# A change to a kernel

A Trainium2 kernel in raw Bass. Each change is traced through the code before it is run; then its result is given, and at the end why.

## The inputs

From the reference program:

~~~python
kernel_name = 'mk_seq_preln_d1_jaxref_r4_3eaa76'
~~~

The reference program's inputs, by name, type and shape:

~~~text
L0_attn_x: float32 [8, 1024, 256]
L0_attn_Win0: float32 [768, 256]
L0_attn_bin0: float32 [768]
L0_attn_Wout0: float32 [256, 256]
L0_attn_bout0: float32 [256]
L0_attn_Win1: float32 [768, 256]
L0_attn_bin1: float32 [768]
L0_attn_Wout1: float32 [256, 256]
L0_attn_bout1: float32 [256]
L0_attn_Win2: float32 [768, 256]
L0_attn_bin2: float32 [768]
L0_attn_Wout2: float32 [256, 256]
L0_attn_bout2: float32 [256]
L0_ffn_routing_W: float32 [8, 256]
L0_ffn_expert_bias: float32 [8]
L0_ffn_sW1: float32 [256, 128]
L0_ffn_sb1: float32 [128]
L0_ffn_sW2: float32 [128, 256]
L0_ffn_sb2: float32 [256]
L0_ffn_rW1: float32 [8, 256, 128]
L0_ffn_rb1: float32 [8, 128]
L0_ffn_rW2: float32 [8, 128, 256]
L0_ffn_rb2: float32 [8, 256]
~~~

## The kernel

This version passes the check below. Parts that the changes do not touch are left out, as marked.

~~~python
from contextlib import ExitStack
import concourse.bass as bass
from concourse import mybir
from concourse.alu_op_type import AluOpType as ALU
F32 = mybir.dt.float32
F32R = mybir.dt.float32r
U32 = mybir.dt.uint32
ACT = mybir.ActivationFunctionType
AX_X = mybir.AxisListType.X
P = 128
BANK = 512
LN_EPS = 1e-5
OVERLAP = 64
SENTINEL = -3.0e38
EXP_TANH = "exp_and_others"
W_STEP, W_NORM, W_SMAX, W_DENSE, W_STACK, W_LEVEL = (1, 1, 1.5), 3, (0.3, 1, 1.5), 0.5, 12, 5
LAG = 2
LOG1P_TERMS = (13, 11, 9, 7, 5, 3)
class Level:
    def __init__(self, width, out_len):
        self.width = width
        self.stride = width - OVERLAP
        self.windows = -(-out_len // width)
        self.out_len = out_len
        self.tokens = (self.windows - 1) * self.stride + width
        self.ktiles = width // P
        self.heads_per_item = BANK // width
        self.items = 4 // self.heads_per_item
        self.per_unit = BANK // width
        self.units = [list(range(u, min(u + self.per_unit, self.windows)))
                      for u in range(0, self.windows, self.per_unit)]
        self.vtiles = self.windows * self.ktiles
    def queries(self, w):
        return min(self.width, self.out_len - w * self.width)
    def unit_len(self, u):
        return sum(self.queries(w) for w in self.units[u])
    def steps(self, u):
        return [(w, kt) for w in self.units[u] for kt in range(self.ktiles)]
    def key_chunks(self):
        return [(c, min(BANK, self.tokens - c)) for c in range(0, self.tokens, BANK)]
def make_levels(seq, width0, n):
    widths = [width0 << i for i in range(n)]
    out_len, levels = seq, []
    for w in reversed(widths):
        lev = Level(w, out_len)
        levels.append(lev)
        out_len = lev.tokens
    return levels[::-1]
def attention_plan(levels, out_tiles):
    plan = [("T1", kt) for kt in range(2)] + [("HOOK", 1)]
    for l, lev in enumerate(levels):
        for hg in range(2):
            for c in range(len(lev.key_chunks())):
                plan += [("K", l, hg, c), ("HOOK", W_DENSE)]
        for u in range(2):
            for hg in range(2):
                plan += [("Q", l, hg, u), ("HOOK", W_DENSE)]
        for v in range(0, lev.vtiles, 2):
            plan += [("V", l, v), ("HOOK", W_DENSE)]
        plan.append(("HOOK", W_STACK))
        if l == len(levels) - 1:
            plan.append(("L1",))
        def smax(n):
            return [[("S", l, n, j, i) for i in range(lev.items)] for j in range(len(lev.steps(n // 2)))]
        def probs(n):
            return [[("ST", l, n, j, i) for i in range(lev.items)] for j in range(len(lev.steps(n // 2)))]
        for j, items in enumerate(smax(0)):
            plan += items
            plan.append(("HOOK", W_SMAX[l]))
        for j, items in enumerate(smax(1)):
            plan += items
            if j == 0:
                plan.append(("MT", l, 0))
            plan.append(("HOOK", W_SMAX[l]))
        owed = []
        for n in range(4):
            ahead = smax(n + 2) if n < 2 else []
            for j, items in enumerate(probs(n)):
                if j < len(ahead):
                    for a, s in zip(items, ahead[j]):
                        plan += [a, s]
                else:
                    plan += items
                plan += owed
                owed = [("PV", l, n, j)]
                if j == len(lev.steps(n // 2)) - 1:
                    owed.append(("NORM", l, n))
                if j == 0 and n < 3:
                    plan.append(("MT", l, n + 1))
                plan.append(("HOOK", W_NORM if n and j == 0 else W_STEP[l]))
                if l == len(levels) - 1 and n == 1:
                    plan += {0: [("L1a",)], 2: [("L1b",)]}.get(j, [])
        plan += owed
        plan.append(("HOOK", W_LEVEL))
    for t in range(0, out_tiles, 2):
        plan.append(("OP", t))
    return plan
def expert_plan(groups, pairs):
    plan = [("F1", 0), ("FN", 0), ("T2", 0), ("LG", 0), ("LT", 0), ("TP", 0), ("CW", 0), ("GAP", 0), ("CT", 0)]
    for g in range(groups):
        more = g + 1 < groups
# ... lines 102 to 111 left out
COST = dict(F1=0, FN=0, T2=0.5, LG=0.7, LT=0.2, TP=0, CW=0, GAP=0, CT=0.3, W1=1.6, W2=4)
LATENCY = {("F1", "FN"): 2, ("FN", "T2"): 1.5, ("T2", "LG"): 2, ("LG", "LT"): 1.5, ("LT", "TP"): 1,
           ("CW", "GAP"): 4, ("GAP", "CT"): 4, ("GAP", "W2"): 0, ("CT", "W1"): 2, ("W1", "W1"): 1,
           ("W1", "W2"): 2.5, ("TP", "CW"): 0.5}
def place_tasks(tasks, hooks):
    scale = sum(COST[t[0]] for t in tasks) / sum(hooks)
    def price(room, some):
        load = sum(COST[t[0]] for t in some)
        stall = sum(LATENCY.get((a[0], c[0]), 0) for a, c in zip(some, some[1:]))
        return (load - room * scale) ** 2 + 2.0 * stall
# ... lines 122 to 125 left out
        for i, (v, _) in best.items():
# ... lines 127 to 135 left out
        out_.append([t for t in tasks[i:j] if t[0] != "GAP"])
        j = i
    return out_[::-1]
def merged(attn, at_hook):
    steps, k = [], 0
    for op in attn:
        if op[0] == "HOOK":
            steps += [("expert", task, n == len(at_hook[k]) - 1) for n, task in enumerate(at_hook[k])]
            steps.append(("hook",))
            k += 1
        else:
            steps.append(("attention", op))
    return steps
def late(steps, kinds, pace, lag):
    steps, i = list(steps), 0
    while i < len(steps):
# ... lines 152 to 161 left out
def block_kernel(nc, x, winT, wout0, wout1, woutT, bins, bouts, wrT, ebias,
                 sw1, sb1, sw2, sb2, rw1, rb1T, rw2, rb2, out):
    B, L, D = x.shape
    H, E = rb1T.shape
    HEADS, DH = 8, 32
    SCALE = float(DH) ** -0.5
    KD = D // P
    TT = L // P
    E1 = E + 1
    C3 = 3 * E1
    GT = 2
    G = TT // GT
    GN = GT * P
    PAIRS = (E1 + 1) // 2
    levels = make_levels(L, 128, 3)
    assert KD == 2 and HEADS == 8 and H == P and all(len(v.units) == 2 for v in levels)
    LT0 = levels[0].tokens // P
    attn = attention_plan(levels, TT)
    tasks = expert_plan(G, PAIRS)
    experts = [task for task in tasks if task[0] != "GAP"]
    steps = merged(attn, place_tasks(tasks, [op[1] for op in attn if op[0] == "HOOK"]))
    vector_steps = late(steps, ("W1", "W2", "T2"), ("K", "Q", "S"), LAG)
    sync_steps = late(steps, ("W2",), (), 1)
    A_KINDS = ("T1", "K", "Q", "V", "S", "MT", "OP")
    a_items = [op for op in attn if op[0] in A_KINDS]
    a_index = {op: i for i, op in enumerate(a_items)}
    NA = len(a_items)
    a_by_act = [op for op in a_items if op[0] == "V"]
    a_by_dve = [op for op in a_items if op[0] != "V"]
    a_act_no = {op: i + 1 for i, op in enumerate(a_by_act)}
    a_dve_no = {op: i + 1 for i, op in enumerate(a_by_dve)}
    hi_ops = [op for op in a_items if op[0] in ("T1", "K", "Q")]
    hi_no = {op: i + 1 for i, op in enumerate(hi_ops)}
    st_items = [op for op in attn if op[0] == "ST"]
    st_no = {op: i + 1 for i, op in enumerate(st_items)}
    NST = len(st_items)
    pv_ops = [op for op in attn if op[0] == "PV"]
    pv_no = {op: i + 1 for i, op in enumerate(pv_ops)}
    NPV = len(pv_ops)
    norm_no = {op: i + 1 for i, op in enumerate([op for op in attn if op[0] == "NORM"])}
    NN = len(norm_no)
    mt_no = {op: i + 1 for i, op in enumerate([op for op in attn if op[0] == "MT"])}
    NM = len(mt_no)
    f_items = []
    for op in experts:
        if op[0] in ("T2", "LG", "LT", "CT", "W2"):
            f_items.append(op)
        if op[0] == "W1":
            f_items += [("CB",) + op[1:], op]
    f_index = {op: i for i, op in enumerate(f_items)}
    NF = len(f_items)
    f_act_no = {op: i + 1 for i, op in enumerate([op for op in f_items if op[0] in ("LG", "CB")])}
    f_dve_no = {op: i + 1 for i, op in enumerate([op for op in f_items if op[0] not in ("LG", "CB")])}
    NFA, NFD = len(f_act_no), len(f_dve_no)
    assert NA % 2 == 0 and NST % 2 == 0 and NPV % 2 == 0 and NF % 2 == 0
    STACK = 12 * 16
    NL = len(levels)
    MAXPOS = max(v.windows * v.width for v in levels)
    MAXTOK = max(v.tokens for v in levels)
    with ExitStack() as ctx:
        def sb(name, shape, dt=F32):
            return ctx.enter_context(nc.sbuf_tensor(name, shape, dt))
        def sem(name):
            return ctx.enter_context(nc.semaphore(name))
# ... lines 226 to 246 left out
        kpack = sb("kpack", [P, 2, 2, MAXPOS])
        qpack = sb("qpack", [P, 2, 2, 2, BANK])
        kst = sb("kst", [98, HEADS, MAXTOK], F32R)
        qst = sb("qst", [98, 2, HEADS, BANK], F32R)
        v_sb = sb("v_sb", [P, 8, D])
# ... lines 252 to 262 left out
        half = sb("half", [P, GT, E])
# ... lines 264 to 269 left out
        nm_hi = rows[32:48, 0:P]
        nm_lo = rows[32:48, P:2 * P]
# ... lines 272 to 287 left out
        ones_b = ones[:, :]
        def bank(name):
            return ctx.enter_context(nc.psum_tensor(name, [P, BANK], F32))
# ... lines 291 to 293 left out
        o_bank, sum_bank = bank("o"), bank("sum")
# ... lines 295 to 299 left out
        a_act = sem("a_act")
        a_dve = sem("a_dve")
        hi_done = sem("hi_done")
        st_ready = sem("st_ready")
        exp_done = sem("exp_done")
        pv_done = sem("pv_done")
        rinv_c = sem("rinv_c")
        on_done = sem("on_done")
        on_hi = sem("on_hi")
        on_lo = sem("on_lo")
        nmh_done = sem("nmh_done")
        stack_k, stack_q = sem("stack_k"), sem("stack_q")
        rows_in = sem("rows_in")
        xln_in, xres_in = sem("xln_in"), sem("xres_in")
        xb_done = sem("xb_done")
        bn1, ag1, rs1_add, rs1_pow, xn1 = sem("bn1"), sem("ag1"), sem("rs1_add"), sem("rs1_pow"), sem("xn1")
        f_ready, f_act, f_dve = sem("f_ready"), sem("f_act"), sem("f_dve")
        bn2, ag2, rs2_add, rs2_pow, xn2_done = sem("bn2"), sem("ag2"), sem("rs2_add"), sem("rs2_pow"), sem("xn2_done")
        x2hi_done = sem("x2hi_done")
        top_c = sem("top_c")
        mask_done = sem("mask_done")
# ... lines 321 to 327 left out
        N_SP = len(LOG1P_TERMS) + 7
        N_TOP = 2 + 1 + 2
        def wait(eng, s, b, per_batch, n, apart=False):
            v = b * per_batch + n
            if not isinstance(v, int) or v > 0:
                eng.wait_ge(s, v)
            if apart and not isinstance(v, int):
                eng.sem_inc(passed, 1)
        def streams(engine_loop, body):
            body(0, None)
            body(1, 0)
            with engine_loop(2, B - 1) as i:
                body(i, i - 1)
            body(B - 1, B - 2)
            body(None, B - 1)
        def walk(steps, attn_op, expert_op, ba, bf):
            if isinstance(ba, int) and ba == 0:
                for op in (("L1",), ("L1a",), ("L1b",)):
                    attn_op(op, 0)
            for step in steps:
                if step[0] == "expert" and bf is not None:
                    expert_op(step[1], bf)
                if step[0] == "attention" and ba is not None:
# ... lines 351 to 353 left out
                    elif not (isinstance(ba, int) and ba == B - 1):
                        attn_op(op, ba + 1)
        def spread(col, n):
            return bass.AP(tensor=col.tensor, offset=col.offset, ap=[col.ap[0], [0, n]])
        def heads_of(l, i):
            n = levels[l].heads_per_item
            return range(i * n, (i + 1) * n)
# ... lines 361 to 376 left out
        N_W = 0
# ... lines 378 to 409 left out
        ALL_LOADS = 16 * len(loads)
        @block.sync
        def _(sp_):
            for dst, src in loads:
                sp_.dma_start(dst, src).then_inc(s_w, 16)
            sp_.wait_ge(s_b2, 2)
            sp_.dma_start(b2_st[0:2 * E1, :].bitcast(F32), b2_hi[0:2 * E1, :]).then_inc(s_b2, 16)
            sp_.dma_start(b2_st[2 * E1:C3, :].bitcast(F32), b2_lo[2 * E1:C3, :]).then_inc(s_b2, 16)
            def attn_op(op, b):
                kind = op[0]
                if kind == "L1":
                    wait(sp_, a_ready, b, NA, 2 - NA)
                    sp_.dma_start(xln[:, :, :], x[b][0:LT0 * P].rearrange("(t p) d -> p t d", p=P))\
                        .then_inc(xln_in, 16)
                if op == ("S", NL - 1, 1, 0, 0):
                    wait(sp_, stack_k, b, NL * STACK, NL * STACK)
                    sp_.dma_start(xres[:, :, :], x[b].rearrange("(t p) d -> p t d", p=P)).then_inc(xres_in, 16)
                if kind == "K" and op == [o for o in a_items if o[0] == "K" and o[1] == op[1]][-1]:
                    wait(sp_, a_dve, b, len(a_by_dve), a_dve_no[op])
                    n = levels[op[1]].tokens
                    for r, part in enumerate((0, 0, 1)):
                        for g in range(4):
                            sp_.dma_start(kst[32 * r:32 * r + 32, g:8:4, 0:n].bitcast(F32),
                                          kpack[32 * g:32 * g + 32, part, :, 0:n]).then_inc(stack_k, 16)
                if kind == "Q" and op == [o for o in a_items if o[0] == "Q" and o[1] == op[1]][-1]:
                    wait(sp_, a_dve, b, len(a_by_dve), a_dve_no[op])
                    for r, part in enumerate((0, 1, 0)):
                        for g in range(4):
                            sp_.dma_start(
                                qst[32 * r:32 * r + 32, :, :, :].bitcast(F32)
                                .rearrange("p u h q -> p (u h) q")[:, g:16:4, :],
                                qpack[32 * g:32 * g + 32, part, :, :, :].rearrange("p u b q -> p (u b) q")).then_inc(stack_q, 16)
                if kind == "MT":
                    _, l, n = op
                    u, hg = n // 2, n % 2
                    wait(sp_, a_dve, b, len(a_by_dve), a_dve_no[op])
                    for r, src in ((96, nm_hi), (97, nm_lo)):
                        dst = qst[r:r + 1, u, 4 * hg:4 * hg + 4, :]
                        sp_.dma_start(dst.bitcast(F32), src).then_inc(rows_in, 16)
            def expert_op(op, b):
                if op[0] == "W2" and op[2] == GT - 1:
                    g = op[1]
                    wait(sp_, f_dve, b, NFD, f_dve_no[op])
                    sp_.dma_start(out[b].rearrange("(t p) d -> p t d", p=P)[:, g * GT:(g + 1) * GT, :],
                                  x1[:, g * GT:(g + 1) * GT, :]).then_inc(out_done, 16)
            streams(sp_.Fori, lambda ba, bf: walk(sync_steps, attn_op, expert_op, ba, bf))
            sp_.wait_ge(out_done, 16 * B * G)
        @block.gpsimd
        def _(pool):
# ... lines 459 to 461 left out
            gp.memset(mhalf[:, :], -0.5).then_inc(s_prep_pool, 1)
            gp.memset(half[:, :, :], 0.5).then_inc(s_prep_pool, 1)
            gp.memset(mone[:, :], -1.0).then_inc(s_prep_pool, 1)
            gp.memset(lgp[:, :, :], SENTINEL).then_inc(s_prep_pool, 1)
# ... lines 466 to 482 left out
            def attn_op(op, b):
                if op == ("L1a",):
                    wait(pool, ag1, b, LT0, LT0, apart=True)
                    gp.tensor_scalar(rs1[:, :], mv1[:, :, 1], LN_EPS, None, ALU.add).then_inc(rs1_add, 1)
                    wait(pool, rs1_add, b, 1, 1)
                    gp.tensor_tensor(rs1[:, :], rs1[:, :], mhalf[:, 0:LT0], ALU.pow).then_inc(rs1_pow, 1)
                if op == ("NORM", NL - 1, 0):
                    wait(pool, xres_in, b, 16, 16)
                    if isinstance(b, int) and b == 0:
                        pool.wait_ge(s_prep_dve, N_DVE_PREP)
                    gp.tensor_tensor(xres[:, :, :], xres[:, :, :],
                                     bass.AP(tensor=brow[:, :].tensor, offset=brow[:, :].offset,
                                             ap=[brow[:, :].ap[0], [0, TT], [1, D]]),
                                     ALU.add).then_inc(xb_done, 1)
                if op[0] == "NORM":
                    _, l, n = op
                    u, hg = n // 2, n % 2
                    cu = levels[l].unit_len(u)
                    wait(pool, on_hi, b, NN, norm_no[op])
                    gp.tensor_tensor(xt_lo[:, hg, u * BANK:u * BANK + cu], o_n[:, 0:cu],
                                     xt_hi[:, hg, u * BANK:u * BANK + cu].bitcast(F32), ALU.subtract)\
                        .then_inc(on_lo, 1)
            def expert_op(op, b):
                g = op[1]
                if op[0] == "F1":
                    wait(pool, ag2, b, G * GT, (g + 1) * GT, apart=True)
                    gp.tensor_scalar(rs2[:, :], mv2[:, :, 1], LN_EPS, None, ALU.add).then_inc(rs2_add, 1)
                    wait(pool, rs2_add, b, G, g + 1)
                    gp.tensor_tensor(rs2[:, :], rs2[:, :], mhalf[:, 0:GT], ALU.pow).then_inc(rs2_pow, 1)
                if op[0] == "CW":
                    wait(pool, sp_c, b, G * N_SP, (g + 1) * N_SP)
                    gp.tensor_tensor(cw[:, 0, :, :], sp[:, 5, :, :], half[:, :, :], ALU.pow).then_inc(cw_c, 1)
                    wait(pool, cw_c, b, G * 5, g * 5 + 1)
                    wait(pool, mask_done, b, G, g + 1)
                    gp.tensor_tensor(cw[:, 1, :, :], cw[:, 0, :, :], mask[:, :, :], ALU.mult).then_inc(cw_c, 1)
                    wait(pool, cw_c, b, G * 5, g * 5 + 2, apart=True)
                    gp.tensor_copy(cst[:, :, 0:E], cw[:, 1, :, :]).then_inc(cw_c, 1)
                    gp.tensor_copy(cst[:, :, 2 * E1:2 * E1 + E], cw[:, 1, :, :]).then_inc(cw_c, 1)
                    wait(pool, cw_c, b, G * 5, g * 5 + 4)
                    gp.tensor_tensor(cst[:, :, E1:E1 + E], cw[:, 1, :, :], cst[:, :, 0:E].bitcast(F32),
                                     ALU.subtract).then_inc(cw_c, 1)
            streams(pool.Fori, lambda ba, bf: walk(steps, attn_op, expert_op, ba, bf))
        N_PE_PREP = 2 * 2 * 2 + 2 * 1 + 2 * 1 + 1
        @block.scalar
        def _(act):
            ac = nc.scalar
            act.wait_ge(s_w, ALL_LOADS)
            n = [0]
            ac.activation(wl_hi[:, 0, :, :], win_st[0], ACT.Copy).then_inc(s_prep_act, 1)
# ... lines 532 to 536 left out
            for l in (1, 2):
                for m in range(2):
                    for c0, cn in ((0, 512), (512, 256)):
                        bk = a_bank[k % 2]
                        act.wait_ge(s_prep_pe, prep_pe_no[("C", l, m, c0)])
                        ac.activation(wl_hi[:, l, m, c0:c0 + cn], bk[:, 0:cn], ACT.Copy).then_inc(s_prep_act, 1)
                        k += 1
            def attn_op(op, b):
                kind = op[0]
                if kind in ("T1", "K", "Q", "V"):
                    i = a_index[op]
                    bk = a_bank[i % 2]
                    wait(act, a_ready, b, NA, i + 1)
                if kind == "T1":
                    ac.activation(xt_hi[:, op[1], 0:LT0 * P], bk[:, 0:LT0 * P], ACT.Copy).then_inc(hi_done, 1)
                if kind == "K":
                    _, l, hg, c = op
                    c0, cn = levels[l].key_chunks()[c]
                    ac.activation(kpack[:, 0, hg, c0:c0 + cn].bitcast(F32R), bk[:, 0:cn], ACT.Identity,
                                  bias=bcol[:, l, 2 + hg:3 + hg]).then_inc(hi_done, 1)
                if kind == "Q":
                    _, l, hg, u = op
                    cn = len(levels[l].units[u]) * levels[l].width
                    ac.activation(qpack[:, 0, u, hg, 0:cn].bitcast(F32R), bk[:, 0:cn],
                                  ACT.Identity, bias=bcol[:, l, hg:hg + 1]).then_inc(hi_done, 1)
                if kind == "V":
                    _, l, v = op
                    nv = min(2, levels[l].vtiles - v)
                    ac.activation(v_sb[:, v:v + nv, :], bk[:, 0:nv * D].rearrange("p (v d) -> p v d", v=nv),
                                  ACT.Copy).then_inc(a_act, 1)
                if kind == "ST":
                    _, l, nn, j, i = op
                    lev = levels[l]
                    w, kt = lev.steps(nn // 2)[j]
                    k, step = st_no[op], pv_no[("PV", l, nn, j)]
                    gs = heads_of(l, i)
                    qv = lev.queries(w)
                    src = st_bank[(k - 1) % 2][:, :].rearrange("p (g q) -> p g q", q=lev.width)[:, :, 0:qv]
                    dst = probs[:, (step - 1) % 2, :].rearrange("p (g q) -> p g q", g=4)[:, gs[0]:gs[-1] + 1, 0:qv]
                    wait(act, st_ready, b, NST, k)
                    wait(act, pv_done, b, NPV, step - 2)
                    ac.activation(dst, src, ACT.Exp, scale=SCALE).then_inc(exp_done, 1)
            def expert_op(op, b):
                g = op[1]
                if op[0] == "T2":
                    i = f_index[op]
                    wait(act, f_ready, b, NF, i + 1)
                    ac.activation(x2_hi[:, :, :], f_bank[i % 2][:, :].rearrange("p (k n) -> p k n", k=KD),
                                  ACT.Copy).then_inc(x2hi_done, 1)
                if op[0] == "LG":
                    i = f_index[op]
                    wait(act, f_ready, b, NF, i + 1)
                    ac.activation(lgt, f_bank[i % 2][0:E, 0:GN], ACT.Identity, bias=ebc[:, 0:1])\
                        .then_inc(f_act, 1)
                if op[0] == "CW":
                    wait(act, f_dve, b, NFD, f_dve_no[("LT", g)])
                    ac.activation(sp[:, 0, :, :], lgp[:, :, 0:E], ACT.Abs).then_inc(abs_done, 1)
                    wait(act, abs_done, b, G, g + 1)
                    ac.activation(sp[:, 1, :, :], sp[:, 0, :, :], ACT.Exp, scale=-1.0).then_inc(e_done, 1)
                if op[0] == "W1":
                    p = op[2]
                    es = range(2 * p, min(2 * p + 2, E1))
                    i, ic = f_index[op], f_index[("CB",) + op[1:]]
                    wait(act, f_ready, b, NF, ic + 1)
                    ac.activation(hs[:, es[0]:es[-1] + 1, :],
                                  f_bank[ic % 2][:, 0:len(es) * GN].rearrange("p (e n) -> p e n", n=GN),
                                  ACT.Copy).then_inc(f_act, 1)
                    wait(act, f_ready, b, NF, i + 1)
                    wait(act, f_dve, b, NFD, f_dve_no[op] - 2)
                    for j, e in enumerate(range(2 * p, min(2 * p + 2, E1))):
                        ac.activation(th[:, p % 2, j, :], f_bank[i % 2][:, j * GN:(j + 1) * GN], ACT.Tanh,
                                      bias=b1h[:, e:e + 1], scale=0.5).then_inc(th_done, 1)
# ... lines 609 to 611 left out
        def _(dve):
# ... lines 613 to 621 left out
            ve.tensor_tensor(wr_lo[:, :, :], wr_st, wr_hi[:, :, :].bitcast(F32), ALU.subtract)\
                .then_inc(s_prep_dve, 1)
            ve.tensor_scalar(w2_sb[:, :, :], w2_sb[:, :, :], 0.5, None, ALU.mult).then_inc(s_prep_dve, 1)
            ve.tensor_copy(bcol[:, 0, :], bins_st[:, 0, :]).then_inc(s_prep_dve, 1)
            ve.tensor_copy(b2_hi.bitcast(F32R), b2_stg).then_inc(s_b2, 1)
# ... lines 627 to 663 left out
            def attn_op(op, b):
# ... lines 665 to 684 left out
                if kind == "T1":
                    ve.tensor_tensor(xt_lo[:, op[1], 0:LT0 * P], bk[:, 0:LT0 * P],
                                     xt_hi[:, op[1], 0:LT0 * P].bitcast(F32), ALU.subtract).then_inc(a_dve, 1)
                if kind == "K":
                    _, l, hg, c = op
                    c0, cn = levels[l].key_chunks()[c]
                    ve.scalar_tensor_tensor(kpack[:, 1, hg, c0:c0 + cn].bitcast(F32R), bk[:, 0:cn],
                                            bcol[:, l, 2 + hg:3 + hg], kpack[:, 0, hg, c0:c0 + cn],
                                            ALU.add, ALU.subtract).then_inc(a_dve, 1)
                if kind == "Q":
                    _, l, hg, u = op
                    cn = len(levels[l].units[u]) * levels[l].width
                    ve.scalar_tensor_tensor(qpack[:, 1, u, hg, 0:cn].bitcast(F32R), bk[:, 0:cn],
                                            bcol[:, l, hg:hg + 1], qpack[:, 0, u, hg, 0:cn],
                                            ALU.add, ALU.subtract).then_inc(a_dve, 1)
                if kind == "S":
                    _, l, n, j, i = op
                    gs = heads_of(l, i)
                    ve.tensor_reduce(mx[:, n % 2, 4 * gs[0] + j:4 * gs[-1] + j + 1:4],
                                     bk[:, :].rearrange("p (g k) -> p g k", g=len(gs)), AX_X, ALU.max)\
                        .then_inc(a_dve, 1)
                if kind == "MT":
                    wait(dve, rows_in, b, 32 * NM, 32 * (mt_no[op] - 1))
                    ve.tensor_scalar(nm_hi.bitcast(F32R), bk[0:16, 0:P], -1.0, None, ALU.mult).then_inc(nmh_done, 1)
                    wait(dve, nmh_done, b, NM, mt_no[op])
                    ve.scalar_tensor_tensor(nm_lo.bitcast(F32R), bk[0:16, 0:P], -1.0, nm_hi,
                                            ALU.mult, ALU.subtract).then_inc(a_dve, 1)
                if kind == "NORM":
                    _, l, n = op
                    u, hg = n // 2, n % 2
                    cu = levels[l].unit_len(u)
                    wait(dve, pv_done, b, NPV, pv_no[("PV", l, n, len(levels[l].steps(u)) - 1)])
                    wait(dve, on_lo, b, NN, norm_no[op] - 1)
                    c3, nb = 3 * (norm_no[op] - 1), cu // DH
                    ve.transpose(o_n[:, 0:cu].bitcast(U32), sum_bank[:, 0:cu].bitcast(U32)).then_inc(rinv_c, 1)
                    wait(dve, rinv_c, b, 3 * NN, c3 + 1)
                    ve.reciprocal(rcol[:, 0:nb], o_n[:, 0:cu:DH]).then_inc(rinv_c, 1)
                    wait(dve, rinv_c, b, 3 * NN, c3 + 2)
                    ve.transpose(rinv[:, 0:cu].bitcast(U32),
                                 bass.AP(tensor=rcol[:, :].tensor, offset=rcol[:, :].offset,
                                         ap=[rcol[:, :].ap[0], [1, nb], [0, DH]]).bitcast(U32))\
                        .then_inc(rinv_c, 1)
                    wait(dve, rinv_c, b, 3 * NN, c3 + 3)
                    ve.tensor_tensor(o_n[:, 0:cu], o_bank[:, 0:cu], rinv[:, 0:cu], ALU.mult).then_inc(on_done, 1)
                    wait(dve, on_done, b, NN, norm_no[op])
                    ve.tensor_copy(xt_hi[:, hg, u * BANK:u * BANK + cu], o_n[:, 0:cu]).then_inc(on_hi, 1)
                if kind == "OP":
# ... lines 732 to 735 left out
                    ve.tensor_tensor(x1[:, t:t + 2, :], bk[:, :].rearrange("p (t d) -> p t d", t=2),
                                     xres[:, t:t + 2, :], ALU.add).then_inc(a_dve, 1)
            def expert_op(op, b):
                g = op[1]
                if op[0] == "F1":
                    wait(dve, a_dve, b, len(a_by_dve), len(a_by_dve))
                    for t in range(GT):
                        ve.bn_stats(st2[:, t, :], x1[:, g * GT + t, :]).then_inc(bn2, 1)
# ... lines 744 to 779 left out
                    def link(ins):
                        c[0] += 1
                        ins.then_inc(sp_c, 1)
                        if c[0] < N_SP:
                            wait(dve, sp_c, b, G * N_SP, base + c[0])
# ... lines 785 to 820 left out
        def _(pe):
# ... lines 822 to 857 left out
            def free_a(b, i):
# ... lines 859 to 868 left out
                else:
                    wait(pe, a_dve, bb, len(a_by_dve), a_dve_no[o])
            def free_f(b, i):
                j = i - 2
# ... lines 873 to 881 left out
                else:
                    wait(pe, f_dve, bb, NFD, f_dve_no[o])
            def three_pass(dst, lh, ll, rh, rl):
                n = 0
                for k in range(KD):
                    for a, c in ((lh, rh), (lh, rl), (ll, rh)):
                        last = te.matmul(dst, a(k), c(k), start=(n == 0), stop=(n == 3 * KD - 1))
                        n += 1
                return last
            def attn_op(op, b):
# ... lines 892 to 902 left out
                if kind in ("K", "Q", "V") and op[2] == 0 and (kind == "K" and op[3] == 0):
                    if op[1] == 0:
                        wait(pe, a_dve, b, len(a_by_dve), 2)
                    else:
                        wait(pe, on_lo, b, NN, 4 * op[1])
# ... lines 908 to 920 left out
                    def windows(t, k):
                        a = t[:, k, tok:tok + lev.width]
                        return bass.AP(tensor=a.tensor, offset=a.offset,
                                       ap=[a.ap[0], [lev.stride, nw], [1, lev.width]])
# ... lines 925 to 927 left out
                if kind == "V":
                    _, l, v = op
                    lev = levels[l]
                    for j in range(min(2, lev.vtiles - v)):
                        w, kt = divmod(v + j, lev.ktiles)
                        tok = w * lev.stride + kt * P
                        last = three_pass(bk[:, j * D:(j + 1) * D],
                                          lambda k: xt_hi[:, k, tok:tok + P], lambda k: xt_lo[:, k, tok:tok + P],
                                          lambda k: wl_hi[:, l, k, 2 * D:3 * D], lambda k: wl_lo[:, l, k, 2 * D:3 * D])
                    last.then_inc(a_ready, 1)
                if kind == "S":
                    _, l, n, j, i_ = op
                    lev = levels[l]
                    u, hg = n // 2, n % 2
                    if (n, j, i_) == (0, 0, 0):
                        wait(pe, stack_k, b, NL * STACK, (l + 1) * STACK)
                        wait(pe, stack_q, b, NL * STACK, (l + 1) * STACK)
                    pos = u * BANK + j * P
                    tok = pos // lev.width * lev.stride
                    for c, g in enumerate(heads_of(l, i_)):
                        h = 4 * hg + g
                        last = te.matmul(bk[:, c * lev.width:(c + 1) * lev.width], qst[0:96, u, h, j * P:(j + 1) * P],
                                         kst[0:96, h, tok:tok + lev.width], start=True, stop=True)
                    last.then_inc(a_ready, 1)
                if kind == "MT":
                    _, l, n = op
                    js = len(levels[l].steps(n // 2))
                    wait(pe, a_dve, b, len(a_by_dve), a_dve_no[("S", l, n, js - 1, levels[l].items - 1)])
                    te.transpose(bk[0:16, 0:P], mx[:, n % 2, :], ident[:, :]).then_inc(a_ready, 1)
                if kind == "ST":
                    _, l, n, j, i_ = op
                    lev = levels[l]
                    u, hg = n // 2, n % 2
                    w, kt = lev.steps(u)[j]
                    k = st_no[op]
                    if (j, i_) == (0, 0):
                        wait(pe, rows_in, b, 32 * NM, 32 * mt_no[("MT", l, n)])
                    wait(pe, exp_done, b, NST, k - 2)
                    tok = w * lev.stride + kt * P
                    for c, g in enumerate(heads_of(l, i_)):
                        h = 4 * hg + g
                        last = te.matmul(st_bank[(k - 1) % 2][:, c * lev.width:(c + 1) * lev.width],
                                         kst[:, h, tok:tok + P],
                                         qst[:, u, h, w * lev.width - u * BANK:(w + 1) * lev.width - u * BANK],
                                         start=True, stop=True)
                    last.then_inc(st_ready, 1)
                if kind == "PV":
                    _, l, n, j = op
                    lev = levels[l]
                    u, hg = n // 2, n % 2
                    w, kt = lev.steps(u)[j]
                    step = pv_no[op]
                    qv = lev.queries(w)
                    col = w * lev.width - u * BANK
                    wait(pe, exp_done, b, NST, st_no[("ST", l, n, j, lev.items - 1)])
                    if op == ("PV", l, n, 0):
                        wait(pe, on_done, b, NN, norm_no[("NORM", l, n)] - 1)
                        if n == 0:
                            wait(pe, a_act, b, len(a_by_act),
                                 a_act_no[[o for o in a_by_act if o[1] == l][-1]])
                    pr = probs[:, (step - 1) % 2, :].rearrange("p (g q) -> p g q", g=4)
                    for dst, lhs in ((o_bank, None), (sum_bank, ones_b)):
                        for g in range(4):
                            h = 4 * hg + g
                            vt = w * lev.ktiles + kt
                            last = te.matmul(dst[32 * g:32 * g + 32, col:col + qv],
                                             v_sb[:, vt, 32 * h:32 * h + 32] if lhs is None else lhs,
                                             pr[:, g, 0:qv], start=(kt == 0), stop=(kt == lev.ktiles - 1))
                    last.then_inc(pv_done, 1)
                if kind == "OP":
                    t0 = op[1]
                    if t0 == 0:
                        wait(pe, on_lo, b, NN, NN)
                    for j in range(2):
                        tok = (t0 + j) * P
                        last = three_pass(bk[:, j * D:(j + 1) * D],
                                          lambda k: xt_hi[:, k, tok:tok + P], lambda k: xt_lo[:, k, tok:tok + P],
                                          lambda k: wo_hi[:, k, :], lambda k: wo_lo[:, k, :])
                    last.then_inc(a_ready, 1)
            def expert_op(op, b):
                g = op[1]
                if op not in f_index:
                    return
                if op[0] == "W1":
                    p = op[2]
                    es = range(2 * p, min(2 * p + 2, E1))
                    if p == 0:
                        wait(pe, f_dve, b, NFD, f_dve_no[("CT", g)])
                    ic = f_index[("CB",) + op[1:]]
                    free_f(b, ic)
                    for j, e in enumerate(es):
                        last = te.matmul(f_bank[ic % 2][:, j * GN:(j + 1) * GN], spread(sel[:, e:e + 1], P), ct[:, :],
                                         start=True, stop=True)
                    last.then_inc(f_ready, 1)
                i = f_index[op]
                bk = f_bank[i % 2]
                free_f(b, i)
                if op[0] == "T2":
                    wait(pe, xn2_done, b, G * GT, (g + 1) * GT)
                    for k in range(KD):
                        for t in range(GT):
                            last = te.transpose(bk[:, k * GN + t * P:k * GN + (t + 1) * P],
                                                xn2[:, t, k * P:(k + 1) * P], ident[:, :])
                    last.then_inc(f_ready, 1)
                if op[0] == "LG":
                    wait(pe, f_dve, b, NFD, f_dve_no[("T2", g)])
                    three_pass(bk[0:E, 0:GN], lambda k: wr_hi[:, k, :], lambda k: wr_lo[:, k, :],
                               lambda k: x2_hi[:, k, :], lambda k: x2_lo[:, k, :]).then_inc(f_ready, 1)
                if op[0] == "LT":
                    wait(pe, f_act, b, NFA, f_act_no[("LG", g)], apart=True)
                    for t in range(GT):
                        last = te.transpose(bk[:, t * E:(t + 1) * E], lgt[:, t * P:(t + 1) * P], ident[0:E, 0:E])
                    last.then_inc(f_ready, 1)
                if op[0] == "CT":
                    wait(pe, cw_c, b, G * 5, (g + 1) * 5)
                    for t in range(GT):
                        last = te.transpose(bk[0:C3, t * P:(t + 1) * P], cst[:, t, :].bitcast(F32), ident[:, :])
                    last.then_inc(f_ready, 1)
                if op[0] == "W1":
                    for j, e in enumerate(es):
                        cols = slice(e * H, (e + 1) * H)
                        last = three_pass(bk[:, j * GN:(j + 1) * GN],
                                          lambda k: w1_hi[:, k, cols], lambda k: w1_lo[:, k, cols],
                                          lambda k: x2_hi[:, k, :], lambda k: x2_lo[:, k, :])
                    last.then_inc(f_ready, 1)
                if op[0] == "W2":
                    wait(pe, f_dve, b, NFD, f_dve_no[("W1", g, PAIRS - 1)])
                    t = op[2]
                    for e in range(E1):
                        te.matmul(bk[:, 0:D], hs[:, e, t * P:(t + 1) * P], w2_sb[:, e, :],
                                  start=(e == 0), stop=False)
                    last = te.matmul(bk[:, 0:D], ct[:, t * P:(t + 1) * P], b2_st[:, :], start=False, stop=True)
                    last.then_inc(f_ready, 1)
# ... lines 1061 to 1070 left out
N_DVE_PREP = 6 + 12 + 2 + 1 + 3
def kernel(**inputs):
# ... lines 1073 to 1077 left out
    def dram(name, a):
        a = np.ascontiguousarray(a)
        arrays[name] = a
        return nc.dram_tensor(name, a.shape, mybir.dt.from_np(a.dtype), kind="ExternalInput").ap()
    a = {k: np.asarray(v) for k, v in inputs.items()}
    x = a["L0_attn_x"]
    args = [
# ... lines 1085 to 1098 left out
        nc.dram_tensor("out", x.shape, F32, kind="ExternalOutput").ap(),
# ... lines 1100 to 1104 left out
~~~

## The check

Each version is built for the chip and then run in the instruction-level simulator with its race detector on. The run must end, and the outputs must be finite and agree with the reference within bounds. A version can fail by a data race, a semaphore race, a deadlock, NaN or inf, wrong values, a read of memory that it has not written, or a refusal by the build. The simulator fills memory that was never written with NaN and refuses most reads of bytes that still belong to an earlier tile.

## Change 1, to the kernel above

~~~diff
--- before.py
+++ after.py
@@ -13,7 +13,8 @@
 OVERLAP = 64
 SENTINEL = -3.0e38
 EXP_TANH = "exp_and_others"
-W_STEP, W_NORM, W_SMAX, W_DENSE, W_STACK, W_LEVEL = (1, 1, 1.5), 3, (0.3, 1, 1.5), 0.5, 12, 5
+W_STEP, W_NORM, W_SMAX, W_DENSE, W_STACK, W_LEVEL = (1, 0.5, 0.8), 3, (0.3, 1, 1.5), 0.5, 2, 5
+W_MID = (0, 0.5, 0.8)
 LAG = 2
 LOG1P_TERMS = (13, 11, 9, 7, 5, 3)
 class Level:
@@ -49,21 +50,23 @@
 def attention_plan(levels, out_tiles):
     plan = [("T1", kt) for kt in range(2)] + [("HOOK", 1)]
     for l, lev in enumerate(levels):
-        for hg in range(2):
-            for c in range(len(lev.key_chunks())):
-                plan += [("K", l, hg, c), ("HOOK", W_DENSE)]
-        for u in range(2):
-            for hg in range(2):
-                plan += [("Q", l, hg, u), ("HOOK", W_DENSE)]
-        for v in range(0, lev.vtiles, 2):
-            plan += [("V", l, v), ("HOOK", W_DENSE)]
+        def dense(items):
+            for it in items:
+                plan.extend([it, ("HOOK", W_DENSE)])
+        keys = [[("K", l, hg, c) for c in range(len(lev.key_chunks()))] for hg in range(2)]
+        queries = [[("Q", l, hg, u) for u in range(2)] for hg in range(2)]
+        dense(keys[0])
+        dense(queries[0])
+        dense(queries[1])
+        dense([("V", l, v) for v in range(0, lev.vtiles, 2)])
+        dense(keys[1])
         plan.append(("HOOK", W_STACK))
         if l == len(levels) - 1:
             plan.append(("L1",))
         def smax(n):
-            return [[("S", l, n, j, i) for i in range(lev.items)] for j in range(len(lev.steps(n // 2)))]
+            return [[("S", l, n, j, i) for i in range(lev.items)] for j in range(len(lev.steps(n % 2)))]
         def probs(n):
-            return [[("ST", l, n, j, i) for i in range(lev.items)] for j in range(len(lev.steps(n // 2)))]
+            return [[("ST", l, n, j, i) for i in range(lev.items)] for j in range(len(lev.steps(n % 2)))]
         for j, items in enumerate(smax(0)):
             plan += items
             plan.append(("HOOK", W_SMAX[l]))
@@ -76,14 +79,18 @@
         for n in range(4):
             ahead = smax(n + 2) if n < 2 else []
             for j, items in enumerate(probs(n)):
-                if j < len(ahead):
-                    for a, s in zip(items, ahead[j]):
-                        plan += [a, s]
-                else:
-                    plan += items
-                plan += owed
-                owed = [("PV", l, n, j)]
-                if j == len(lev.steps(n // 2)) - 1:
+                both = [[a] for a in items]
+                for k, a in enumerate(ahead[j] if j < len(ahead) else []):
+                    both[k].append(a)
+                half = (len(both) + 1) // 2
+                plan += sum(both[:half], [])
+                plan += owed[:1]
+                if len(both) > half:
+                    plan.append(("HOOK", W_MID[l]))
+                plan += sum(both[half:], [])
+                plan += owed[1:]
+                owed = [("PV", l, n, j), ("PS", l, n, j)]
+                if j == len(lev.steps(n % 2)) - 1:
                     owed.append(("NORM", l, n))
                 if j == 0 and n < 3:
                     plan.append(("MT", l, n + 1))
@@ -195,7 +202,7 @@
     st_items = [op for op in attn if op[0] == "ST"]
     st_no = {op: i + 1 for i, op in enumerate(st_items)}
     NST = len(st_items)
-    pv_ops = [op for op in attn if op[0] == "PV"]
+    pv_ops = [op for op in attn if op[0] == "PS"]
     pv_no = {op: i + 1 for i, op in enumerate(pv_ops)}
     NPV = len(pv_ops)
     norm_no = {op: i + 1 for i, op in enumerate([op for op in attn if op[0] == "NORM"])}
@@ -308,7 +315,8 @@
         on_hi = sem("on_hi")
         on_lo = sem("on_lo")
         nmh_done = sem("nmh_done")
-        stack_k, stack_q = sem("stack_k"), sem("stack_q")
+        stack_k = [sem("stack_k0"), sem("stack_k1")]
+        stack_q = [sem("stack_q0"), sem("stack_q1")]
         rows_in = sem("rows_in")
         xln_in, xres_in = sem("xln_in"), sem("xres_in")
         xb_done = sem("xb_done")
@@ -422,30 +430,24 @@
                     sp_.dma_start(xln[:, :, :], x[b][0:LT0 * P].rearrange("(t p) d -> p t d", p=P))\
                         .then_inc(xln_in, 16)
                 if op == ("S", NL - 1, 1, 0, 0):
-                    wait(sp_, stack_k, b, NL * STACK, NL * STACK)
+                    for hg in range(2):
+                        wait(sp_, stack_k[hg], b, NL * STACK, NL * STACK)
                     sp_.dma_start(xres[:, :, :], x[b].rearrange("(t p) d -> p t d", p=P)).then_inc(xres_in, 16)
-                if kind == "K" and op == [o for o in a_items if o[0] == "K" and o[1] == op[1]][-1]:
+                if kind == "K" and op == [o for o in a_items if o[:3] == op[:3]][-1]:
                     wait(sp_, a_dve, b, len(a_by_dve), a_dve_no[op])
-                    n = levels[op[1]].tokens
+                    n, hg = levels[op[1]].tokens, op[2]
                     for r, part in enumerate((0, 0, 1)):
                         for g in range(4):
-                            sp_.dma_start(kst[32 * r:32 * r + 32, g:8:4, 0:n].bitcast(F32),
-                                          kpack[32 * g:32 * g + 32, part, :, 0:n]).then_inc(stack_k, 16)
-                if kind == "Q" and op == [o for o in a_items if o[0] == "Q" and o[1] == op[1]][-1]:
+                            sp_.dma_start(kst[32 * r:32 * r + 32, 4 * hg + g, 0:n].bitcast(F32),
+                                          kpack[32 * g:32 * g + 32, part, hg, 0:n]).then_inc(stack_k[hg], 16)
+                if kind == "Q" and op == [o for o in a_items if o[:3] == op[:3]][-1]:
+                    hg = op[2]
                     wait(sp_, a_dve, b, len(a_by_dve), a_dve_no[op])
                     for r, part in enumerate((0, 1, 0)):
                         for g in range(4):
                             sp_.dma_start(
-                                qst[32 * r:32 * r + 32, :, :, :].bitcast(F32)
-                                .rearrange("p u h q -> p (u h) q")[:, g:16:4, :],
-                                qpack[32 * g:32 * g + 32, part, :, :, :].rearrange("p u b q -> p (u b) q")).then_inc(stack_q, 16)
-                if kind == "MT":
-                    _, l, n = op
-                    u, hg = n // 2, n % 2
-                    wait(sp_, a_dve, b, len(a_by_dve), a_dve_no[op])
-                    for r, src in ((96, nm_hi), (97, nm_lo)):
-                        dst = qst[r:r + 1, u, 4 * hg:4 * hg + 4, :]
-                        sp_.dma_start(dst.bitcast(F32), src).then_inc(rows_in, 16)
+                                qst[32 * r:32 * r + 32, :, 4 * hg + g, :].bitcast(F32),
+                                qpack[32 * g:32 * g + 32, part, :, hg, :]).then_inc(stack_q[hg], 16)
             def expert_op(op, b):
                 if op[0] == "W2" and op[2] == GT - 1:
                     g = op[1]
@@ -496,7 +498,7 @@
                                      ALU.add).then_inc(xb_done, 1)
                 if op[0] == "NORM":
                     _, l, n = op
-                    u, hg = n // 2, n % 2
+                    hg, u = n // 2, n % 2
                     cu = levels[l].unit_len(u)
                     wait(pool, on_hi, b, NN, norm_no[op])
                     gp.tensor_tensor(xt_lo[:, hg, u * BANK:u * BANK + cu], o_n[:, 0:cu],
@@ -564,11 +566,20 @@
                     nv = min(2, levels[l].vtiles - v)
                     ac.activation(v_sb[:, v:v + nv, :], bk[:, 0:nv * D].rearrange("p (v d) -> p v d", v=nv),
                                   ACT.Copy).then_inc(a_act, 1)
+                if kind == "MT":
+                    _, l, n = op
+                    hg, u = n // 2, n % 2
+                    wait(act, a_dve, b, len(a_by_dve), a_dve_no[op])
+                    for r, src in ((96, nm_hi), (97, nm_lo)):
+                        dst = qst[r:r + 1, u, 4 * hg:4 * hg + 4, :]
+                        act.dma_start(dst.bitcast(F32), src).then_inc(rows_in, 16)
                 if kind == "ST":
                     _, l, nn, j, i = op
+                    if (nn, j, i) == (0, 0, 0):
+                        wait(act, stack_q[1], b, NL * STACK, (l + 1) * STACK)
                     lev = levels[l]
-                    w, kt = lev.steps(nn // 2)[j]
-                    k, step = st_no[op], pv_no[("PV", l, nn, j)]
+                    w, kt = lev.steps(nn % 2)[j]
+                    k, step = st_no[op], pv_no[("PS", l, nn, j)]
                     gs = heads_of(l, i)
                     qv = lev.queries(w)
                     src = st_bank[(k - 1) % 2][:, :].rearrange("p (g q) -> p g q", q=lev.width)[:, :, 0:qv]
@@ -711,9 +722,9 @@
                                             ALU.mult, ALU.subtract).then_inc(a_dve, 1)
                 if kind == "NORM":
                     _, l, n = op
-                    u, hg = n // 2, n % 2
+                    hg, u = n // 2, n % 2
                     cu = levels[l].unit_len(u)
-                    wait(dve, pv_done, b, NPV, pv_no[("PV", l, n, len(levels[l].steps(u)) - 1)])
+                    wait(dve, pv_done, b, NPV, pv_no[("PS", l, n, len(levels[l].steps(u)) - 1)])
                     wait(dve, on_lo, b, NN, norm_no[op] - 1)
                     c3, nb = 3 * (norm_no[op] - 1), cu // DH
                     ve.transpose(o_n[:, 0:cu].bitcast(U32), sum_bank[:, 0:cu].bitcast(U32)).then_inc(rinv_c, 1)
@@ -938,10 +949,10 @@
                 if kind == "S":
                     _, l, n, j, i_ = op
                     lev = levels[l]
-                    u, hg = n // 2, n % 2
-                    if (n, j, i_) == (0, 0, 0):
-                        wait(pe, stack_k, b, NL * STACK, (l + 1) * STACK)
-                        wait(pe, stack_q, b, NL * STACK, (l + 1) * STACK)
+                    hg, u = n // 2, n % 2
+                    if n % 2 == 0 and (j, i_) == (0, 0):
+                        wait(pe, stack_k[hg], b, NL * STACK, (l + 1) * STACK)
+                        wait(pe, stack_q[hg], b, NL * STACK, (l + 1) * STACK)
                     pos = u * BANK + j * P
                     tok = pos // lev.width * lev.stride
                     for c, g in enumerate(heads_of(l, i_)):
@@ -951,13 +962,13 @@
                     last.then_inc(a_ready, 1)
                 if kind == "MT":
                     _, l, n = op
-                    js = len(levels[l].steps(n // 2))
+                    js = len(levels[l].steps(n % 2))
                     wait(pe, a_dve, b, len(a_by_dve), a_dve_no[("S", l, n, js - 1, levels[l].items - 1)])
                     te.transpose(bk[0:16, 0:P], mx[:, n % 2, :], ident[:, :]).then_inc(a_ready, 1)
                 if kind == "ST":
                     _, l, n, j, i_ = op
                     lev = levels[l]
-                    u, hg = n // 2, n % 2
+                    hg, u = n // 2, n % 2
                     w, kt = lev.steps(u)[j]
                     k = st_no[op]
                     if (j, i_) == (0, 0):
@@ -971,12 +982,12 @@
                                          qst[:, u, h, w * lev.width - u * BANK:(w + 1) * lev.width - u * BANK],
                                          start=True, stop=True)
                     last.then_inc(st_ready, 1)
-                if kind == "PV":
+                if kind in ("PV", "PS"):
                     _, l, n, j = op
                     lev = levels[l]
-                    u, hg = n // 2, n % 2
+                    hg, u = n // 2, n % 2
                     w, kt = lev.steps(u)[j]
-                    step = pv_no[op]
+                    step = pv_no[("PS", l, n, j)]
                     qv = lev.queries(w)
                     col = w * lev.width - u * BANK
                     wait(pe, exp_done, b, NST, st_no[("ST", l, n, j, lev.items - 1)])
@@ -986,14 +997,15 @@
                             wait(pe, a_act, b, len(a_by_act),
                                  a_act_no[[o for o in a_by_act if o[1] == l][-1]])
                     pr = probs[:, (step - 1) % 2, :].rearrange("p (g q) -> p g q", g=4)
-                    for dst, lhs in ((o_bank, None), (sum_bank, ones_b)):
-                        for g in range(4):
-                            h = 4 * hg + g
-                            vt = w * lev.ktiles + kt
-                            last = te.matmul(dst[32 * g:32 * g + 32, col:col + qv],
-                                             v_sb[:, vt, 32 * h:32 * h + 32] if lhs is None else lhs,
-                                             pr[:, g, 0:qv], start=(kt == 0), stop=(kt == lev.ktiles - 1))
-                    last.then_inc(pv_done, 1)
+                    dst = o_bank if kind == "PV" else sum_bank
+                    for g in range(4):
+                        h = 4 * hg + g
+                        vt = w * lev.ktiles + kt
+                        last = te.matmul(dst[32 * g:32 * g + 32, col:col + qv],
+                                         v_sb[:, vt, 32 * h:32 * h + 32] if kind == "PV" else ones_b,
+                                         pr[:, g, 0:qv], start=(kt == 0), stop=(kt == lev.ktiles - 1))
+                    if kind == "PS":
+                        last.then_inc(pv_done, 1)
                 if kind == "OP":
                     t0 = op[1]
                     if t0 == 0:
~~~

### Trace

1. The diff, hunk by hunk.
 - Weights: `W_STEP` and `W_STACK` change and `W_MID` is new. They are hook weights only.
 - `attention_plan`: the order becomes K hg0, Q hg0, Q hg1, V, K hg1. `smax` and `probs` use `steps(n % 2)`. `PV` is split into `PV` and `PS`, with a hook between the halves.
 - `pv_ops` counts `PS`.
 - `stack_k` and `stack_q` become one semaphore per hg.
 - Sync: kst and qst copies are per hg, both `stack_k` are waited on before xres, and the MT copies are removed.
 - Pool, DVE and PE: `hg, u = n // 2, n % 2`.
 - ACT: MT copies are added, with a wait on `stack_q[1]` at the first ST.
 - PE: stack waits at n = 0 and 2. PV fills o_bank, PS fills sum_bank and increments `pv_done`.

2. Level sizes. `len(v.units) == 2` at width 512 gives two windows, so tokens = 448+512 = 960. Width 256 gives ceil(960/256) = 4 windows, units [0,1],[2,3], tokens 832. Width 128 gives 7 windows, units of 4 and 3, tokens 512. Steps are level 0: 4 and 3; level 1: 4 and 4; level 2: 4 and 4. Items are 1, 2 and 4.

3. Does the plan still emit every S before its MT? For n=0, `ahead = smax(2)` has the length of `probs(0)` because both have u=0; n=1 with `smax(3)` likewise has 3 and 3 at level 0. MT(2) comes at n=1, j=0, after all of S(2). MT(3) comes at n=2, j=0, after all of S(3). Each precedes its ST. The item counts match in `both[k].append(a)`.

4. Can the split PV/PS lose a group or a wait? Level 0 has one item: half=1, so ST, PV(j-1), PS(j-1). Level 2 has four: ST,ST, PV(j-1), hook, ST,ST, PS(j-1). The final `plan += owed` emits PV, PS and NORM. `NPV` is still one per step, so parity holds. `step = pv_no[("PS", l, n, j)]` serves both kinds. ACT overwrites probs slot `(step-1)%2` after `pv_done >= step-2`; that increment sits on the last PS matmul, and the Trainium skill's TensorE page states that matmuls complete in program order, so the earlier PV reads are over. PS(j-2) precedes the ST items of j in PE order, so no circle forms there.

5. Could PS(n,0) overwrite sum_bank before NORM(n-1) reads it? `if op == ("PV", l, n, 0)` waits `on_done` for the previous NORM. PS(n,0) follows that PV on PE, and `on_done` comes after the DVE transpose of sum_bank. NORM waits for the PS count, so o_bank is complete too. Start and stop flags remain per kt with disjoint window columns, in different banks for o and sum.

6. Stack semaphores. Each hg gets 3×4 = 12 copies per level at 16 each, which is 192 = `STACK`. Waits for all 192 at level l are `(l + 1) * STACK`. Can level l+1's increments mix with that wait? Their copies need `a_dve` of K/Q(l+1), which PE produces after S(l,0) and S(l,2). Full totals are awaited, in line with the skill's DMA rule that only the full increment means landed data.

7. Copy shapes: `kst[32r.., 4*hg+g, 0:n]` is [32,n], matching `kpack[.., part, hg, 0:n]`. `qst[.., :, 4*hg+g, :]` is [32,2,512], matching `qpack[.., part, :, hg, :]`. The old `g:8:4` gave heads g and g+4, the same mapping. The K trigger `o[:3] == op[:3]` picks the last chunk of one hg; Q picks u=1.

8. Is kpack or qpack rewritten while a copy reads it? ACT writes level l+1 only after `a_ready` from PE, which had already waited for both hg copies at n=0 and n=2. For kst and qst, the next copies wait on DVE results of matmuls issued after all ST of the previous level. xres waits on both `stack_k` totals, and sync issued those copies earlier in its own order.

9. MT on ACT. The wait `a_dve_no[op]` covers nm_lo, and `nmh_done` was awaited before nm_lo was computed. nm is not rewritten until `rows_in` reaches `32*(mt_no-1)`, so each 32-step is unambiguous. PE's ST waits `32*mt_no`. Earlier ST reads of rows 96 and 97 finished before the MT transpose completed. An ACT queue may issue plain copies (HWDGE).

10. Can ACT waiting on DVE make a circle? DVE's list delays only expert work, so what DVE runs before MT has ACT parts earlier in ACT's list. PE's work before MT needs earlier work, such as exp, evacuations, the stack copies and the earlier `rows_in` copies. The wait on `stack_q[1]` is served by sync copies from before V. How `late` and `place_tasks` react to the new hooks is partly left out.

11. NORM and the next level: with n=1 as (hg0,u1), xt columns 512.. are written; `on_lo` 4*l still requires all four. K(l,0,0) is still the first dense item, so its wait covers Q, V and K hg1.

12. What fills mx now? The reduce writes `mx[:, n % 2, 4*gs[0]+j ...:4]`. Slot n%2 is now u. At level 0, n=1 has j=0..2, so columns 3, 7, 11 and 15 of slot 1 are not written before `te.transpose(bk[0:16, 0:P], mx[:, n % 2, :], ...)`. Formerly n=1 was u=0 and filled all 16. A first read of unwritten bytes follows unless preparation clears mx. Such preparation lines are left out (466 to 482, 613 to 621 and 627 to 663 among them). Numerically the affected rows land in qst columns 384..511 of u=1, which level 0's windows 4 to 6 (columns 0..383) do not read; levels 1 and 2 write four steps. The old qpack copy likewise moves columns 384..511 of u=1, which level 0's Q (cn=384) does not write, so some clearing or tolerance of unused blocks is implied, though for mx it is not shown.

13. Weighing: order, counts and waits close. The riskiest new access is the transpose of mx slot 1 at level 0, n=1; no printed line either clears or leaves bare those columns, and their values reach no result. The printed accumulation, copies and semaphores otherwise close, chiefly by `rows_in` and the per-hg stack waits. The forecast is a pass, with an unwritten read as the main alternative.

Verdict before the run: it passes the check (chance of passing: 62 in 100).

### Result

The version passed the check.

## Why change 1 passed

A near version failed with a semaphore race:

~~~text
SemaphoreRace: PE (I-8583) waits for semaphore $119 stack_q >= 192, which can be met by SP (I-99) (incremented it to 16), SP (I-100) (incremented it to 32), SP (I-101) (incremented it to 48), SP (I-102) (incremented it to 64), SP (I-103) (incremented it to 80), SP (I-104) (incremented it to 96), SP (I-105) (incremented it to 112), SP (I-106) (incremented it to 128), SP (I-107) (incremented it to 144), SP (I-108) (incremented it to 160), SP (I-109) (incremented it to 176), SP (I-110) (incremented it to 192) and also by SP (I-103) (incremented it to 80), SP (I-104) (incremented it to 96), SP (I-105) (incremented it to 112), SP (I-106) (incremented it to 128), SP (I-107) (incremented it to 144) [cut]
~~~

From that version to this one:

~~~diff
--- before.py
+++ after.py
@@ -316,5 +316,6 @@
         on_lo = sem("on_lo")
         nmh_done = sem("nmh_done")
-        stack_k, stack_q = sem("stack_k"), sem("stack_q")
+        stack_k = [sem("stack_k0"), sem("stack_k1")]
+        stack_q = [sem("stack_q0"), sem("stack_q1")]
         rows_in = sem("rows_in")
         xln_in, xres_in = sem("xln_in"), sem("xres_in")
@@ -430,5 +431,6 @@
                         .then_inc(xln_in, 16)
                 if op == ("S", NL - 1, 1, 0, 0):
-                    wait(sp_, stack_k, b, 2 * NL * STACK, 2 * NL * STACK)
+                    for hg in range(2):
+                        wait(sp_, stack_k[hg], b, NL * STACK, NL * STACK)
                     sp_.dma_start(xres[:, :, :], x[b].rearrange("(t p) d -> p t d", p=P)).then_inc(xres_in, 16)
                 if kind == "K" and op == [o for o in a_items if o[:3] == op[:3]][-1]:
@@ -438,5 +440,5 @@
                         for g in range(4):
                             sp_.dma_start(kst[32 * r:32 * r + 32, 4 * hg + g, 0:n].bitcast(F32),
-                                          kpack[32 * g:32 * g + 32, part, hg, 0:n]).then_inc(stack_k, 16)
+                                          kpack[32 * g:32 * g + 32, part, hg, 0:n]).then_inc(stack_k[hg], 16)
                 if kind == "Q" and op == [o for o in a_items if o[:3] == op[:3]][-1]:
                     hg = op[2]
@@ -446,5 +448,5 @@
                             sp_.dma_start(
                                 qst[32 * r:32 * r + 32, :, 4 * hg + g, :].bitcast(F32),
-                                qpack[32 * g:32 * g + 32, part, :, hg, :]).then_inc(stack_q, 16)
+                                qpack[32 * g:32 * g + 32, part, :, hg, :]).then_inc(stack_q[hg], 16)
             def expert_op(op, b):
                 if op[0] == "W2" and op[2] == GT - 1:
@@ -575,5 +577,5 @@
                     _, l, nn, j, i = op
                     if (nn, j, i) == (0, 0, 0):
-                        wait(act, stack_q, b, 2 * NL * STACK, (2 * l + 2) * STACK)
+                        wait(act, stack_q[1], b, NL * STACK, (l + 1) * STACK)
                     lev = levels[l]
                     w, kt = lev.steps(nn % 2)[j]
@@ -950,6 +952,6 @@
                     hg, u = n // 2, n % 2
                     if n % 2 == 0 and (j, i_) == (0, 0):
-                        wait(pe, stack_k, b, 2 * NL * STACK, (2 * l + hg + 1) * STACK)
-                        wait(pe, stack_q, b, 2 * NL * STACK, (2 * l + hg + 1) * STACK)
+                        wait(pe, stack_k[hg], b, NL * STACK, (l + 1) * STACK)
+                        wait(pe, stack_q[hg], b, NL * STACK, (l + 1) * STACK)
                     pos = u * BANK + j * P
                     tok = pos // lev.width * lev.stride
~~~

The weak place is the stack semaphores. The change lets a PE wait cover one hg's copies while the other hg's copies may already be in flight. With one counter, `(2 * l + hg + 1) * STACK` gives 192 at l=0, hg=0. The near version's message shows `stack_q >= 192` being met by SP (I-99) to (I-110), twelve copies of 16; the plan puts Q hg0 first and 16 × 12 = 192, so these are the hg0 copies. The second set, after "and also by", starts at (I-103), without (I-99) to (I-102), and is cut after (I-107); to reach 192 without those four copies it needs four from after (I-110), and the next copies on `stack_q` in the plan are hg1's. DMA increments of copies that are in flight together are unordered, so a count of 192 does not say which copies landed. The skill's DMA page gives the same rule: two DMAs in flight sharing a semaphore can fill each other's count.

This version's `.then_inc(stack_q[hg], 16)` and `wait(pe, stack_q[hg], b, NL * STACK, (l + 1) * STACK)` count exactly one hg's 12 copies per level, and the next level's copies follow matmuls that PE issues after these waits. So only that full set meets the count. The former kernel used one counter safely because its wait needed all 12 copies of the level, each covering both hg.

On a chip. No chip run of this version is shown, and a pass in the simulator leaves that open.

The trace in hindsight. The forecast was right. Step 6 decided it: 3×4 = 12 copies, 192 per hg and level, with the next level's increments behind PE's waits. The near run settles why the counters are split.

Step 10's "served by sync copies from before V" holds: sync issues Q's copies in plan order, and the plan places Q hg1 just before V.

Step 12's open doubt, unwritten columns 3, 7, 11 and 15 of mx slot 1 at level 0, is settled for the simulator by the pass; the clearing lines, if any, are left out. Step 10 also rested on the left-out part of `late` and `place_tasks`.

To carry over. When a change splits a batch of DMA copies so that a wait needs only part of it, check that each increment of the same semaphore that the wait does not count is ordered after the wait or after the increments that the wait counts.
